# A change to a kernel

A Trainium2 kernel in raw Bass. Each change is traced through the code before it is run; then its result is given, and at the end why.

## The inputs

From the reference program:

~~~python
kernel_name = 'mk_gnn_preln_d4_gnn_r8_f17e12'
~~~

The reference program's inputs, by name, type and shape:

~~~text
x: float32 [256, 768]
src: int32 [4352]
dst: int32 [4352]
edge_type_3: int32 [4352]
edge_type_4: int32 [4352]
L0_gnn_query_embs: float32 [8, 64, 768]
L0_gnn_W_rel1: float32 [3, 768, 768]
L0_gnn_W_root1: float32 [768, 768]
L0_gnn_b1: float32 [768]
L0_gnn_W_rel2: float32 [3, 768, 768]
L0_gnn_W_root2: float32 [768, 768]
L0_gnn_b2: float32 [768]
L0_gnn_Wg: float32 [768, 1536]
L0_gnn_bg: float32 [768]
L0_gnn_Wq: float32 [768, 1536]
L0_gnn_bq: float32 [768]
L1_gnn_W1: float32 [4, 768, 768]
L1_gnn_root1: float32 [768, 768]
L1_gnn_b1: float32 [768]
L1_gnn_W2: float32 [4, 768, 768]
L1_gnn_root2: float32 [768, 768]
L1_gnn_b2: float32 [768]
L1_gnn_W3: float32 [4, 768, 768]
L1_gnn_root3: float32 [768, 768]
L1_gnn_b3: float32 [768]
L2_gnn_W1: float32 [768, 256]
L2_gnn_a_src1: float32 [4, 64]
L2_gnn_a_dst1: float32 [4, 64]
L2_gnn_b1: float32 [256]
L2_gnn_W2: float32 [256, 256]
L2_gnn_a_src2: float32 [1, 256]
L2_gnn_a_dst2: float32 [1, 256]
L2_gnn_b2: float32 [256]
L2_gnn_Wm1: float32 [256, 256]
L2_gnn_bm1: float32 [256]
L2_gnn_Wm2: float32 [256, 768]
L2_gnn_bm2: float32 [768]
L3_gnn_W1: float32 [768, 768]
L3_gnn_a_src1: float32 [8, 96]
L3_gnn_a_dst1: float32 [8, 96]
L3_gnn_b1: float32 [768]
L3_gnn_W2: float32 [768, 768]
L3_gnn_a_src2: float32 [1, 768]
L3_gnn_a_dst2: float32 [1, 768]
L3_gnn_b2: float32 [768]
~~~

## The kernel

This version passes the check below. Parts that the changes do not touch are left out, as marked.

~~~python
from contextlib import ExitStack
import concourse.bass as bass
from concourse import mybir
P = 128
N = 256
NT = N // P
F = 768
KC = F // P
FH = F // 2
E = 4352
EC = E // P
B, L = 8, 64
NB = N // B
LH = L // 2
R3, R4 = 3, 4
PACK = 4608.0
MID = 2048.0
ROUND = 1.5 * 2.0 ** 23
ZU = 2
FOLDED = [s % 5 in (1, 3) and s < KC * B - 2 for s in range(KC * B)]
STEPS = KC * B
NU = 33
NEG = -1.0e30
EPS = 1e-5
SLOPE = 0.2
F32, F32R, BF16 = mybir.dt.float32, mybir.dt.float32r, mybir.dt.bfloat16
I32, I16 = mybir.dt.int32, mybir.dt.int16
ALU, ACT, AX = mybir.AluOpType, mybir.ActivationFunctionType, mybir.AxisListType
C_IOTA, C_P, C_P64, C_P32 = 0, N, N + 1, N + 2
C_ALL = N + 3
SLOTS = 8
PSLOTS = 3
SELK = 8
BIAS_ROWS = 4
GAT = [(4, 64, 0, 256, 0), (1, 256, 512, 768, 256), (8, 96, 1024, 1792, 768), (1, 768, 2560, 3328, 1536)]
GB_M1, GB_M2 = 512, 2304
PIECES = [[(t, h0, min(hn, 4)) for t in range(NT) for h0 in range(0, hn, 4)] for hn, *_ in GAT]
PBASE = [sum(len(p) for p in PIECES[:g]) for g in range(len(GAT))]
PROJ = [(6, 256, 0, 30), (2, 256, 1536, 30), (2, 256, 2048, 30), (2, 768, 2560, 30), (6, 768, 0, 31), (6, 768, 0, 32)]
PTILE = [0, 3, 4, 5, 6, 9, 12]
class Chain:
    def __init__(self, eng, sem):
        self.eng, self.sem, self.n = eng, sem, 0
    def step(self, ins):
        self.n += 1
        ins.then_inc(self.sem, 1)
        self.eng.wait_ge(self.sem, self.n)
def build(nc, x, ei, qT, consts, brows, gbias, gavec, W, out):
    ctx = ExitStack()
    with ctx:
        at = [nc.sbuf_base]
        def place(size):
            o = (at[0] + 31) // 32 * 32
            at[0] = o + size
            return o
        def sb(name, shape, dt, off=None):
            size = 1
            for s in shape[1:]:
                size *= s
            size *= {F32: 4, F32R: 4, I32: 4, BF16: 2, I16: 2}[dt]
            o = place(size) if off is None else off
            return nc.alloc_sbuf_tensor_at(name, shape, dt, offset=o)
        def sem(name):
            return ctx.enter_context(nc.semaphore(name))
        ps = ctx.enter_context(nc.psum_tensor("ps", [P, 8, 512], F32))
# ... lines 66 to 69 left out
        YTh = sb("yt_hi", [P, 2, KC, N], F32R, y_off)
        YTl = sb("yt_lo", [P, 2, KC, N], F32R)
        H = sb("h", [P, NT, F], F32)
        t_off = place(6144)
        qiT = sb("qi_t", [P, KC, N], F32, t_off)
        A3 = sb("a3", [P, NT, R3, N], F32R)
        A4i = sb("a4_i", [P, NT, R4, N], I16)
        deg3 = sb("deg3", [P, R3, N], I16)
        deg4 = sb("deg4", [P, R4, N], I16)
        rinv = sb("rinv", [P, N], F32, t_off)
        X = sb("x", [P, NT, F], F32)
        ident = sb("ident", [P, P], F32)
        ones = sb("ones", [P, P], F32R)
        identb = sb("ident_b", [P, P], BF16)
        SELn = sb("sel_node", [P, 2, 1024], F32R)
        SELl = sb("sel_query", [P, 2, 512], F32R)
        selb = sb("sel_row", [P, SELK, P], F32R)
        Bias = sb("bias", [P, 2 * F], F32R)
        q_off = place(12288)
        qTf = sb("q_t", [P, KC, B * L], F32, q_off)
        z_off = place(36864)
        HG = sb("hg", [P, B // 2, F], F32R, z_off)
        QG = sb("qg", [P, B, F], F32R, z_off + 4 * F * B // 2)
        g_off = place(24576)
        small = sb("small", [P, 128], F32)
        mhalf = sb("mhalf", [P, NT], F32)
        bias_in = sb("bias_in", [BIAS_ROWS, 2 * F], F32, z_off + 12288)
        edge_i = sb("edge_i", [P, 4, EC], I32, t_off)
        edge_f = sb("edge_f", [P, 5, EC], F32, t_off + 16 * EC)
        oh_off = (t_off + 36 * EC + 31) // 32 * 32
        iota = sb("iota", [P, N], BF16, oh_off)
        const_in = sb("const_in", [P, C_ALL], F32, oh_off + 1536)
        OH = sb("onehot_src", [P, SLOTS, N], BF16, g_off)
        V = sb("onehot_dst", [P, SLOTS, 3 * N], BF16, g_off + 2 * SLOTS * N)
        A4t = sb("a4_setup", [P, NT, R4, N], F32R, g_off + 8 * SLOTS * N)
        off_l = sb("offset_l", [P, P], BF16, oh_off + 512)
        off_r = sb("offset_r", [P, FH], BF16, oh_off + 768)
        other = sb("other_count", [P, NT, 3 * N], F32, z_off)
        rest = sb("rest_count", [P, NT, N], F32, z_off + 6144)
        Hh = sb("h_hi", [P, NT, F], F32R, g_off)
        Hl = sb("h_lo", [P, NT, F], F32R, g_off + 6144)
        PR = sb("prod", [P, PSLOTS, 2048], F32, g_off)
        alpha = sb("alpha", [P, NT, F], F32, g_off + 12288)
        tq = sb("tanh_q", [P, NT, F], F32, g_off + 18432)
        A4 = sb("a4", [P, NT, R4, N], F32R, z_off)
        hau = sb("h_aug", [P, 1568], F32, z_off)
        MR = sb("max_rows", [64, N], F32R, z_off + 6400)
        av = sb("a_vec", [P, 4096], F32, z_off + 8192)
        cnt = sb("count", [P, 2, NT, N], F32, z_off + 24576)
        noedge_d = sb("no_edge_dst", [P, 2, NT, N], BF16, z_off + 28672)
        noedge_s = sb("no_edge_src", [P, 2, NT, N], BF16, z_off + 30720)
        looped = sb("looped", [P, NT, N], F32, z_off + 32768)
        AR = sb("logit_rows", [64, 2, N], F32R, z_off + 34816)
        gb = sb("g_bias", [P, 3072], F32, q_off)
        zb = sb("attn", [P, 2, 2048], F32, g_off)
        gtmp = sb("gat_tmp", [P, 2048], F32, g_off + 16384)
        gout = sb("g_out", [P, NT, F], F32, y_off + 6144)
        elu_t = sb("elu_t", [P, NT, F], F32, g_off)
        w_landed = [sem(f"w_landed{j}") for j in range(3)]
        vector_step = sem("vector_step")
        consts_in = sem("consts_in")
        edges_in = sem("edges_in")
        x_in = sem("x_in")
        queries_in = sem("queries_in")
        biases_in = sem("biases_in")
        vectors_in = sem("vectors_in")
        offsets_set = sem("offsets_set")
        selectors_set = sem("selectors_set")
        bias_rows_set = sem("bias_rows_set")
        onehots_ready = sem("onehots_ready")
        onehots_used = sem("onehots_used")
        counts_ready = sem("counts_ready")
        setup_counts_copied = sem("setup_counts_copied")
        degrees_ready = sem("degrees_ready")
        degrees_read = sem("degrees_read")
        query_hi = sem("query_hi")
        query_lo = sem("query_lo")
        qg_hi_ready = sem("qg_hi_ready")
        qg_lo_ready = sem("qg_lo_ready")
        w_hi_ready = sem("w_hi_ready")
        w_lo_ready = sem("w_lo_ready")
        w_used = sem("w_used")
        variance_ready = sem("variance_ready")
        rstd_ready = sem("rstd_ready")
        norm_ready = sem("norm_ready")
        h_ready = sem("h_ready")
        h_hi_ready = sem("h_hi_ready")
        h_lo_ready = sem("h_lo_ready")
        sums_ready = sem("sums_ready")
        sums_scaled = sem("sums_scaled")
        rinv_ready = sem("rinv_ready")
        yt_hi_ready = sem("yt_hi_ready")
        yt_lo_ready = sem("yt_lo_ready")
        out_ready = sem("out_ready")
        a4_ready = sem("a4_ready")
        residual_added = sem("residual_added")
        hg_hi_ready = sem("hg_hi_ready")
        hg_lo_ready = sem("hg_lo_ready")
        gate_args_ready = sem("gate_args_ready")
        sigmoid_ready = sem("sigmoid_ready")
        products_ready = sem("products_ready")
        halves_added = sem("halves_added")
        partial_sums_ready = sem("partial_sums_ready")
        qi_ready = sem("qi_ready")
        qi_hi_ready = sem("qi_hi_ready")
        qi_lo_ready = sem("qi_lo_ready")
        qi_transposed = sem("qi_transposed")
        tanh_ready = sem("tanh_ready")
        alpha_ready = sem("alpha_ready")
        diff_ready = sem("diff_ready")
        alpha_diff_ready = sem("alpha_diff_ready")
        count_matrix_ready = sem("count_matrix_ready")
        count_matrix_transposed = sem("count_matrix_transposed")
        p_h_ready = sem("p_h_ready")
        p_tile_ready = sem("p_tile_ready")
        p_hi_ready = sem("p_hi_ready")
        p_lo_ready = sem("p_lo_ready")
        p_out_ready = sem("p_out_ready")
        g_h_copied = sem("g_h_copied")
        g_dst_products = sem("g_dst_products")
        g_parts_ready = sem("g_parts_ready")
        g_parts_transposed = sem("g_parts_transposed")
        g_part_rows_ready = sem("g_part_rows_ready")
        g_masked_ready = sem("g_masked_ready")
        g_masked_read = sem("g_masked_read")
        g_max_ready = sem("g_max_ready")
        g_max_transposed = sem("g_max_transposed")
        g_max_rows_ready = sem("g_max_rows_ready")
        g_logits_ready = sem("g_logits_ready")
        g_maxima_ready = sem("g_maxima_ready")
        g_leak_ready = sem("g_leak_ready")
        g_leaky_ready = sem("g_leaky_ready")
        g_shifted_ready = sem("g_shifted_ready")
        g_exp_ready = sem("g_exp_ready")
        g_weights_pool = sem("g_weights_pool")
        g_weights_vector = sem("g_weights_vector")
        g_sums_ready = sem("g_sums_ready")
# ... lines 207 to 211 left out
        def nodes(ap):
            return ap.rearrange("(t p) f -> p t f", p=P)
        def two_banks(nt):
            return ps[:, 2 * nt:2 * nt + 2, 0:FH]
        def halves(ap):
            return ap.rearrange("p (h f) -> p h f", h=2)
        def tile3(j):
            return ps[:, 4 + j, :].rearrange("p (k n) -> p k n", k=2)
        def head_views(g):
            hn, c = GAT[g][:2]
            w = hn * N
            hv = hau[:, 0:NT * hn * (c + 1)].rearrange("p (t h c) -> p t h c", t=NT, h=hn)
            return hn, c, w, (w + 511) // 512, hv
        def piece_views(g, u):
            t, h0, n = PIECES[g][u]
            w = n * N
            nb = (w + 511) // 512
            zt = zb[:, t, h0 * N:h0 * N + w].rearrange("p (b n) -> p b n", b=nb)
            return zt, ps[:, 4 + 2 * (u % 2):4 + 2 * (u % 2) + nb, 0:min(512, w)], ps[:, 2 * (u % 2):2 * (u % 2) + nb, 0:min(512, w)]
        def masked_bank(g, t):
            return 4 * (1 - t) if GAT[g][0] * N > 1024 else 2 * t
        def piece_counts(g, u):
            t, h0, n = PIECES[g][u]
            return (zb[:, t, h0 * N:(h0 + n) * N].rearrange("p (h n) -> p h n", h=n),
                    cnt[:, g // 2, t, :].unsqueeze(1).broadcast_to([P, n, N]))
        def wait_out(eng, group, t, U):
            if t == 0:
                eng.wait_ge(out_ready, group + 1)
            else:
                eng.wait_ge(w_used, 3 * U + 3)
        @block.sync
        def _(sp):
            def load_slab(U, j):
                sp.dma_start(Wr[:, j, :], W[U, :, j, :] if isinstance(U, int)
                             else W[bass.DynSlice(U, 1), :, j, :].rearrange("o p f -> p (o f)")).then_inc(w_landed[j], 16)
            sp.dma_start(const_in[:], consts).then_inc(consts_in, 16)
            sp.dma_start(bias_in[:], brows).then_inc(biases_in, 16)
            for j in range(3):
                load_slab(0, j)
            with sp.Fori(1, NU) as U:
                for j in range(3):
                    sp.wait_ge(w_lo_ready, 3 * U + (j - 2))
                    load_slab(U, j)
            for t in range(NT):
                sp.wait_ge(result_ready, t + 1)
                sp.dma_start(nodes(out)[:, t, :], X[:, t, :]).then_inc(stored, 16)
            sp.wait_ge(stored, 16 * NT)
        @block.gpsimd
        def _(pool):
            def w_lo(U):
                for j in range(3):
                    w_lo_slab(U, j)
            def w_lo_slab(U, j):
                pool.wait_ge(w_hi_ready, 3 * U + (j + 1))
                pool.tensor_tensor(Wl[:, j, :], Wr[:, j, :], Wh[:, j, :], ALU.subtract).then_inc(w_lo_ready, 1)
            def w_lo_half(U, j, n):
                pool.wait_ge(w_hi_ready, 3 * U + (j + 1))
                c = slice(n * F, (n + 1) * F)
                ins = pool.tensor_tensor(Wl[:, j, c], Wr[:, j, c], Wh[:, j, c], ALU.subtract)
                if n == 1:
                    ins.then_inc(w_lo_ready, 1)
            def rstd(n):
                pool.wait_ge(variance_ready, n + 1)
                pool.tensor_tensor(small[:, 48:50], small[:, 44:46], mhalf[:], ALU.pow).then_inc(rstd_ready, 1)
            pool.memset(off_l[:], MID / P)
            pool.memset(off_r[:], -PACK)
            pool.memset(mhalf[:], -0.5).then_inc(offsets_set, 1)
            pool.wait_ge(consts_in, 16)
            def equal(out_, count, rest_, col):
                return pool.tensor_scalar(out_, count.broadcast_to(rest_), const_in[:, col:col + 1], None, ALU.is_equal)
            num = const_in[:, C_IOTA:C_IOTA + P]
            pool.tensor_scalar(ones[:], num, 0.0, 1.0, ALU.mult, ALU.add)
            pool.tensor_scalar(Bias[:], num[:, 0:1].broadcast_to([P, 2 * F]), 0.0, None, ALU.mult)
            equal(selb[:], num[:, 0:SELK].unsqueeze(2), [P, SELK, P], C_P32)
            pool.tensor_scalar(ident[:], num, const_in[:, C_P:C_P + 1], None, ALU.is_equal).then_inc(selectors_set, 1)
            w_lo(0)
            rstd(0)
            for b in range(2):
                equal(SELn[:, b, :].rearrange("p (n l) -> p n l", l=LH), num[:, b * NB:(b + 1) * NB].unsqueeze(2),
                      [P, NB, LH], C_P64)
            for h in range(2):
                ins = equal(SELl[:, h, :].rearrange("p (n l) -> p n l", l=LH),
                            num[:, h * LH:(h + 1) * LH].unsqueeze(1), [P, NB // 2, LH], C_P64)
            ins.then_inc(selectors_set, 1)
            w_lo(1)
            with pool.Fori(0, 2) as i:
                for v in range(1, 6):
                    w_lo(7 * i + (1 + v))
                for f in range(KC):
                    for b in range(B):
                        st = f * B + b
                        if f > 0 and b in (2, 3):
                            if f < 4:
                                w_lo_half(7 * i + 7, f - 1, b - 2)
                            else:
                                w_lo_half(7 * i + 8, f - 4, b - 2)
                        if st == STEPS - 1:
                            continue
                        pool.wait_ge(products_ready, ZU * (STEPS * i + (st + 1)))
                        sums = PR[:, st % PSLOTS, 0:1024]
                        ins = pool.tensor_tensor(sums, sums, PR[:, st % PSLOTS, 1024:2048], ALU.add)
                        if FOLDED[st]:
                            ins.then_inc(halves_added, 1)
                            pool.wait_ge(halves_added, sum(FOLDED) * i + sum(FOLDED[:st + 1]))
                            s3 = sums.rearrange("p (n l) -> p n l", l=LH)
                            ins = pool.tensor_tensor(s3[:, :, 0:LH // 2], s3[:, :, 0:LH // 2], s3[:, :, LH // 2:LH], ALU.add)
                        ins.then_inc(partial_sums_ready, 1)
                w_lo_slab(7 * i + 8, 2)
            rstd(1)
            with pool.Fori(0, 3) as i:
                for v in range(5):
                    w_lo(5 * i + (16 + v))
            rstd(2)
            def attention(g):
                hn, c, w, _, hv = head_views(g)
                o_d = GAT[g][3]
                pool.wait_ge(g_h_copied, 2 * g + 2)
                if g > 0:
                    pool.wait_ge(g_sums_ready, 2 * g)
                pool.tensor_tensor(zb[:, 0, 0:NT * hn * c].rearrange("p (t h c) -> p t h c", t=NT, h=hn), hv[:, :, :, 0:c],
                                   av[:, o_d:o_d + hn * c].rearrange("p (h c) -> p h c", h=hn).unsqueeze(1).broadcast_to(
                                       [P, NT, hn, c]), ALU.mult).then_inc(g_dst_products, 1)
                for u in range(len(PIECES[g]) // 2):
                    pool.wait_ge(g_exp_ready, PBASE[g] + u + 1)
                    z3, c3 = piece_counts(g, u)
                    pool.tensor_tensor(z3, z3, c3, ALU.mult).then_inc(g_weights_pool, 1)
            pool.wait_ge(vectors_in, 32)
            attention(0)
            attention(1)
            w_lo_slab(31, 0)
            rstd(3)
            w_lo_slab(31, 1)
            w_lo_slab(31, 2)
            attention(2)
            w_lo(32)
            attention(3)
        @block.scalar
        def _(act):
            def copy(o, i):
                return act.activation(o, i, ACT.Copy)
            def w_hi_slab(U, j, first=False):
                act.wait_ge(w_landed[j], 16 * U + 16)
                if not first:
                    act.wait_ge(w_used, 3 * U + (j - 2))
                copy(Wh[:, j, :], Wr[:, j, :]).then_inc(w_hi_ready, 1)
            def w_hi_piece(U, j, n):
                if n == 0:
                    act.wait_ge(w_landed[j], 16 * U + 16)
                    act.wait_ge(w_used, 3 * U + (j - 2))
                c = slice(n * FH, (n + 1) * FH)
                ins = copy(Wh[:, j, c], Wr[:, j, c])
                if n == 3:
                    ins.then_inc(w_hi_ready, 1)
            def w_hi(U, first=False):
                for j in range(3):
                    w_hi_slab(U, j, first)
            def yt_hi(T, slot, scaled=None):
                for j in range(3):
                    if scaled is None:
                        act.wait_ge(sums_ready, T + (j + 1))
                    else:
                        act.wait_ge(sums_scaled, scaled + (j + 1))
                    copy(YTh[:, slot, 2 * j:2 * j + 2, :], tile3(j)).then_inc(yt_hi_ready, 1)
            def relu_norm(n, h_sem):
                act.wait_ge(norm_ready, 2 * n + 2)
                for t in range(NT):
                    act.activation(H[:, t, :], H[:, t, :], ACT.Relu).then_inc(h_sem, 1)
            def h_hi(n):
                act.wait_ge(h_ready, n)
                for t in range(NT):
                    copy(Hh[:, t, :], H[:, t, :]).then_inc(h_hi_ready, 1)
            act.dma_start(edge_i[:], ei).then_inc(edges_in, 16)
            act.dma_start(qTf[:], qT).then_inc(queries_in, 16)
            act.dma_start(X[:], nodes(x)).then_inc(x_in, 16)
            act.wait_ge(queries_in, 16)
            for t in range(2):
                copy(YTh[:, t, :, :], qTf[:, :, t * N:(t + 1) * N]).then_inc(query_hi, 1)
            w_hi(0, first=True)
            relu_norm(0, h_ready)
            for t in range(2):
                for u in range(NT):
                    if t == 0:
                        act.wait_ge(out_ready, u + 1)
                    else:
                        wait_out(act, 2, u, 0)
                    for g in range(2):
                        copy(halves(QG[0:64, 4 * t + 2 * u + g, :]), ps[64 * g:64 * g + 64, 2 * u:2 * u + 2, 0:FH]
                             ).then_inc(qg_hi_ready, 1)
                if t == 0:
                    act.wait_ge(counts_ready, 1)
                    copy(A4t[:], A4i[:]).then_inc(setup_counts_copied, 1)
                    w_hi_slab(1, 0)
            for j in (1, 2):
                w_hi_slab(1, j)
            with act.Fori(0, 2) as i:
                yt_hi(15 * i, 0)
                h_hi(4 * i + 2)
                for v in range(4):
                    if v < 3:
                        yt_hi(None, (v + 1) % 2, 9 * i + 3 * v)
                    w_hi(7 * i + (2 + v))
                for t in range(NT):
                    wait_out(act, 3 * i + 3, t, 7 * i + 4)
                    act.activation(halves(H[:, t, :]), two_banks(t), ACT.Relu).then_inc(h_ready, 1)
                yt_hi(15 * i + 12, 0)
                w_hi(7 * i + 6)
                def hg_hi(pair):
                    if pair % 2 == 0:
                        wait_out(act, 3 * i + 4, pair // 2, 7 * i + 5)
                    r = 64 * (pair % 2)
                    copy(halves(HG[0:64, pair, :]), ps[r:r + 64, 2 * (pair // 2):2 * (pair // 2) + 2, 0:FH]
                         ).then_inc(hg_hi_ready, 1)
                hg_hi(0)
                hg_hi(1)
                for f in range(KC):
                    for b in range(B):
                        st = f * B + b
                        if st in (1, 3):
                            hg_hi(2 + st // 2)
                        for k in range(2 * ZU):
                            act.wait_ge(gate_args_ready, 2 * ZU * STEPS * i + (2 * ZU * st + k + 1))
                            act.activation(ps[:, 4 + k, :], ps[:, 4 + k, :], ACT.Sigmoid).then_inc(sigmoid_ready, 1)
                            if f > 0 and b < 2 and k % 2 == 1:
                                if f < 4:
                                    w_hi_piece(7 * i + 7, f - 1, 2 * b + k // 2)
                                else:
                                    w_hi_piece(7 * i + 8, f - 4, 2 * b + k // 2)
                        if f > 0 and b == 2:
                            act.wait_ge(qi_ready, STEPS * i + B * f)
                            copy(YTh[:, 1, f - 1, :], qiT[:, f - 1, :]).then_inc(qi_hi_ready, 1)
                act.wait_ge(qi_ready, STEPS * i + STEPS)
                copy(YTh[:, 1, KC - 1, :], qiT[:, KC - 1, :]).then_inc(qi_hi_ready, 1)
                act.wait_ge(qi_transposed, i + 1)
                tflat = ps[:, 4:7, :].rearrange("p b n -> p (b n)")
                for t in range(NT):
                    act.activation(tq[:, t, :], tflat[:, t * F:(t + 1) * F], ACT.Tanh).then_inc(tanh_ready, 1)
                for t in range(NT):
                    wait_out(act, 3 * i + 5, t, 7 * i + 7)
                    act.activation(halves(alpha[:, t, :]), two_banks(t), ACT.Sigmoid).then_inc(alpha_ready, 1)
                w_hi_slab(7 * i + 8, 2)
            act.wait_ge(alpha_diff_ready, 4)
            act.dma_start(av[:], gavec.partition_broadcast(P)).then_inc(vectors_in, 16)
            act.dma_start(gb[:], gbias.partition_broadcast(P)).then_inc(vectors_in, 16)
            copy(A4[:], A4i[:]).then_inc(a4_ready, 1)
            relu_norm(1, h_ready)
            with act.Fori(0, 2) as i:
                yt_hi(15 * i + 30, 0)
                h_hi(2 * i + 12)
                for v in range(5):
                    if v < 4:
                        yt_hi(None, (v + 1) % 2, 12 * i + (18 + 3 * v))
                    w_hi(5 * i + (16 + v))
                for t in range(NT):
                    wait_out(act, i + 9, t, 5 * i + 19)
                    act.activation(halves(H[:, t, :]), two_banks(t), ACT.Relu).then_inc(h_ready, 1)
            yt_hi(60, 0)
            h_hi(16)
            for v in range(5):
                if v < 4:
                    yt_hi(None, (v + 1) % 2, 42 + 3 * v)
                w_hi(26 + v)
            relu_norm(2, p_h_ready)
            def proj_hi(q):
                for j in range(PTILE[q + 1] - PTILE[q]):
                    act.wait_ge(p_tile_ready, PTILE[q] + j + 1)
                    copy(YTh[:, 0, 2 * j:2 * j + 2, :], tile3(j)).then_inc(p_hi_ready, 1)
            def gat(g, q):
                hn, c, _, _, _ = GAT[g]
                hv = hau[:, 0:NT * hn * (c + 1)].rearrange("p (t h c) -> p t h c", t=NT, h=hn)
                for t in range(NT):
                    act.wait_ge(p_out_ready, 2 * q + t + 1)
                    if hn * c == F:
                        src = two_banks(t)
                        if hn == 1:
                            dst = halves(hv[:, t, 0, 0:c])
                            copy(dst, src).then_inc(g_h_copied, 1)
                        else:
                            for u in range(2):
                                ins = copy(hv[:, t, 4 * u:4 * u + 4, 0:c],
                                           ps[:, 2 * t + u, 0:FH].rearrange("p (h c) -> p h c", c=c))
                            ins.then_inc(g_h_copied, 1)
                    else:
                        copy(hv[:, t, :, 0:c], ps[:, 2 * t, 0:hn * c].rearrange("p (h c) -> p h c", c=c)).then_inc(g_h_copied, 1)
                def exponentials(u):
                    act.wait_ge(g_shifted_ready, PBASE[g] + u + 1)
                    z3, _ = piece_counts(g, u)
                    act.activation(z3, z3, ACT.Exp).then_inc(g_exp_ready, 1)
# ... lines 499 to 514 left out
            w_hi(31, first=True)
            relu_norm(3, p_h_ready)
            proj_hi(4)
            gat(2, 4)
# ... lines 519 to 524 left out
        def _(pe):
            def parts(slot, k, t, Wk, cols=((0, 0, FH), (1, FH, FH))):
                out_ = []
                for Y, Wx in ((YTh, Wh), (YTh, Wl), (YTl, Wh)):
                    for bank, c0, w in cols:
                        out_.append((ps[:, 2 * t + bank, 0:w], Y[:, slot, k, t * P:(t + 1) * P], Wk(Wx, c0, w)))
                return out_
            def slab_chunk(k):
                return lambda Wx, c0, w: Wx[:, k // 2, (k % 2) * F + c0:(k % 2) * F + c0 + w]
            def bias_mm(row, slot):
                for t in range(NT):
                    for h in range(2):
                        if isinstance(slot, int):
                            rhs = Bias[:, slot * F + h * FH:slot * F + (h + 1) * FH]
                        else:
                            rhs = Bias[:, bass.DynSlice(slot * F + h * FH, FH)]
                        pe.matmul(ps[:, 2 * t + h, 0:FH], selb[:, row, :], rhs, start=True, stop=False)
            def product(U, slot, ready, bias, last=False, release=True, fresh=False, between=None):
                if bias is not None:
                    bias_mm(*bias)
                def chunks(j, t, end):
                    for k in (2 * j, 2 * j + 1):
                        for n, (o, a, b_) in enumerate(parts(slot, k, t, slab_chunk(k))):
                            mm = pe.matmul(o, a, b_, start=(fresh and k == 0 and n < 2),
                                           stop=(end and k == KC - 1 and n >= 4))
                    return mm
# ... lines 551 to 562 left out
            def transposed(src, sem_, src_ready, count, chunks=KC):
                for t in range(NT):
                    pe.wait_ge(src_ready, count - (1 - t))
                    for j in range(chunks // 2):
                        for kk in range(2):
                            k = 2 * j + kk
                            ins = pe.transpose(ps[:, 4 + j, kk * N + t * P:kk * N + (t + 1) * P],
                                               src[:, t, k * P:(k + 1) * P], ident[:])
                        if t == NT - 1:
                            ins.then_inc(sem_, 1)
            def aggregate(A, r, prev):
                for j in range(3):
                    pe.wait_ge(yt_lo_ready, prev + (j + 1))
                    for kk in range(2):
                        k = 2 * j + kk
                        n = 0
                        for t in range(NT):
                            for Hx in (Hh, Hl):
                                ins = pe.matmul(ps[:, 4 + j, kk * N:(kk + 1) * N], Hx[:, t, k * P:(k + 1) * P],
                                                A[:, t, r, :], start=(n == 0), stop=(n == 3))
                                n += 1
                    ins.then_inc(sums_ready, 1)
            def count_chunk(slot, last, ready):
                pe.wait_ge(onehots_ready, ready)
                for t in range(NT):
                    for u in range(2):
                        ins = pe.matmul(ps[:, 4 + 2 * t + u, 0:FH], OH[:, slot, t * P:(t + 1) * P],
                                        V[:, slot, u * FH:(u + 1) * FH], start=False, stop=last)
                ins.then_inc(onehots_used, 1)
# ... lines 592 to 594 left out
            def count_group(i):
                for u in range(SLOTS):
                    count_chunk(u, False, SLOTS * i + (u + 1))
            with pe.Fori(0, 2) as i:
                count_group(i)
            pe.wait_ge(bias_rows_set, 1)
            pe.wait_ge(query_lo, 1)
            product(0, 0, None, (3, 1), last=True, release=False)
# ... lines 603 to 619 left out
            pe.wait_ge(degrees_read, 1)
            pe.wait_ge(selectors_set, 2)
            with pe.Fori(0, 2) as i:
                T = 15 * i
                U = 7 * i + 1
                transposed(H, sums_ready, h_ready, 4 * i + 2)
                def first_sums():
                    pe.wait_ge(h_lo_ready, 2 * i + 2)
                    aggregate(A3, 0, T)
                pe.wait_ge(qg_lo_ready, 8)
                for v in range(4):
                    product(U + v, v % 2, T + 3 * v, (0, i) if v == 0 else None, last=v == 3,
                            between=first_sums if v == 0 else None)
                    if v < 2:
                        aggregate(A3, v + 1, T + 3 * (v + 1))
                transposed(H, sums_ready, h_ready, 4 * i + 4)
                product(U + 4, 0, T + 12, None, last=True, fresh=True)
                def gate_arguments(f, b, u):
                    k = ZU * (f * B + b) + u
                    if k >= ZU:
                        pe.wait_ge(products_ready, ZU * STEPS * i + (k - 1))
                    for h in range(2):
                        pe.matmul(ps[:, 4 + 2 * u + h, :], HG[:, b // 2, f * P:(f + 1) * P],
                                  SELn[:, b % 2, h * 512:(h + 1) * 512], start=True, stop=False)
                        pe.matmul(ps[:, 4 + 2 * u + h, :], QG[:, b, f * P:(f + 1) * P], SELl[:, u, :],
                                  start=False, stop=True).then_inc(gate_args_ready, 1)
# ... lines 646 to 687 left out
            def layer1(i, last):
                T = 15 * i + 30
                U = 5 * i + 15
                transposed(H, sums_ready, h_ready, 2 * i + 12)
                def first_sums():
                    if not last:
                        pe.wait_ge(a4_ready, 1)
                    pe.wait_ge(h_lo_ready, 2 * i + 6)
                    aggregate(A4, 0, T)
# ... lines 697 to 732 left out
                def bank_of(base, h):
                    return ps[:, base + h // 2, (h % 2) * N:(h % 2 + 1) * N]
# ... lines 735 to 748 left out
                def logits(u):
                    t, h0, n = PIECES[g][u]
                    bank = 4 + 2 * (u % 2)
                    for h in range(0, n, 2):
                        m = min(2, n - h)
                        pe.matmul(ps[:, bank + h // 2, 0:m * N].rearrange("p (h n) -> p h n", h=m),
                                  AR[:, 0, t * P:(t + 1) * P], selb[0:64, h0 + h:h0 + h + m, 0:1].broadcast_to([64, m, N]),
                                  start=True, stop=False)
                        for k in range(h, h + m):
                            ins = pe.matmul(bank_of(bank, k), selb[0:64, h0 + k, :], AR[:, 1, :], start=False,
                                            stop=(k == h + m - 1))
                    ins.then_inc(g_logits_ready, 1)
                def maxima(u):
                    t, h0, n = PIECES[g][u]
                    for k in range(n):
                        o = bank_of(2 * (u % 2), k)
                        pe.matmul(o, selb[0:64, h0 + k, :], MR[:], start=True, stop=False)
                        ins = pe.matmul(o, identb[:], noedge_s[:, loop, t, :], start=False, stop=True)
                    ins.then_inc(g_maxima_ready, 1)
# ... lines 768 to 802 left out
            project(3)
            project(4)
            gat(2)
            project(5)
            gat(3)
        @block.vector
        def _(dve):
            ch = Chain(dve, vector_step)
            TT = dve.tensor_tensor
            def norm_stats(src):
                for t in range(NT):
                    for h in range(2):
                        ins = dve.bn_stats(small[:, 12 * t + 6 * h:12 * t + 6 * h + 6], src[:, t, h * FH:(h + 1) * FH])
                ch.step(ins)
                for t in range(NT):
                    ins = dve.bn_aggr(small[:, 24 + 2 * t:26 + 2 * t],
                                      small[:, 12 * t:12 * t + 12])
                ch.step(ins)
                mv = small[:, 24:28].rearrange("p (t s) -> p t s", t=NT)
                dve.tensor_scalar(small[:, 44:46], mv[:, :, 1], EPS, None, ALU.add).then_inc(variance_ready, 1)
            def norm_apply(src, n):
                dve.wait_ge(rstd_ready, n + 1)
                for t in range(NT):
                    dve.tensor_scalar(H[:, t, :], src[:, t, :], small[:, 24 + 2 * t:25 + 2 * t], small[:, 48 + t:49 + t],
                                      ALU.subtract, ALU.mult).then_inc(norm_ready, 1)
            def h_lo(n):
                for t in range(NT):
                    dve.wait_ge(h_hi_ready, n + (t + 1))
                    TT(Hl[:, t, :], H[:, t, :], Hh[:, t, :], ALU.subtract).then_inc(h_lo_ready, 1)
            def yt_lo_tile(T, slot, j):
                dve.wait_ge(yt_hi_ready, T + (j + 1))
                TT(YTl[:, slot, 2 * j:2 * j + 2, :], tile3(j), YTh[:, slot, 2 * j:2 * j + 2, :],
                   ALU.subtract).then_inc(yt_lo_ready, 1)
            def yt_root(T):
                for j in range(3):
                    yt_lo_tile(T, 0, j)
            def yt_relation(T, slot, deg, r, nth):
                dve.reciprocal(rinv[:], deg[:, r, :]).then_inc(rinv_ready, 1)
                dve.wait_ge(rinv_ready, nth)
                for j in range(4):
                    if j < 3:
                        dve.wait_ge(sums_ready, T + (j + 1))
                        TT(tile3(j), tile3(j), rinv[:].unsqueeze(1).broadcast_to([P, 2, N]),
                           ALU.mult).then_inc(sums_scaled, 1)
                    if j > 0:
                        yt_lo_tile(T, slot, j - 1)
            dve.wait_ge(consts_in, 16)
            dve.tensor_copy(iota[:], const_in[:, C_IOTA:C_IOTA + N])
            dve.wait_ge(edges_in, 16)
            ef = lambda k: edge_f[:, k, :]
            dve.tensor_copy(ef(0), edge_i[:, 0, :])
            ch.step(dve.tensor_copy(ef(1), edge_i[:, 1, :]))
            tmp = small[:, 64:64 + EC]
            for k, col, t0 in ((2, 2, 0), (3, 3, 0), (4, 3, 2)):
                ch.step(dve.tensor_scalar(tmp, edge_i[:, col, :], float(t0 + 1), PACK, ALU.is_equal, ALU.mult))
                ch.step(dve.scalar_tensor_tensor(out=ef(k), in0=edge_i[:, col, :], scalar=float(t0), in1=tmp,
                                                 op0=ALU.is_equal, op1=ALU.add))
            def onehots(c, slot, wait):
                if wait is not None:
                    dve.wait_ge(onehots_used, wait)
                col = lambda k: (edge_f[:, k, c:c + 1] if isinstance(c, int) else edge_f[:, k, bass.DynSlice(c, 1)])
                dve.tensor_scalar(OH[:, slot, :], iota[:], col(0), None, ALU.is_equal)
                for k in range(3):
                    ins = dve.tensor_scalar(V[:, slot, k * N:(k + 1) * N], iota[:], col(1), col(2 + k),
                                            ALU.is_equal, ALU.mult)
                ins.then_inc(onehots_ready, 1)
            for u in range(SLOTS):
                onehots(u, u, None)
            dve.wait_ge(biases_in, 16)
            dve.wait_ge(selectors_set, 1)
            ch.step(dve.tensor_copy(Bias[0:BIAS_ROWS, :], bias_in[:]))
            TT(Bias[32:32 + BIAS_ROWS, :], bias_in[:], Bias[0:BIAS_ROWS, :], ALU.subtract).then_inc(bias_rows_set, 1)
            for t in range(2):
                dve.wait_ge(query_hi, t + 1)
                TT(YTl[:, t, :, :], qTf[:, :, t * N:(t + 1) * N], YTh[:, t, :, :], ALU.subtract).then_inc(query_lo, 1)
            dve.wait_ge(x_in, 16)
            norm_stats(X)
            with dve.Fori(1, EC // SLOTS) as i:
                for u in range(SLOTS):
                    onehots(SLOTS * i + u, u, SLOTS * (i - 1) + (u + 1))
            norm_apply(X, 0)
            def qg_lo(t):
                for k in range(4 * t, 4 * t + 4):
                    u, g = k % 4 // 2, k % 2
                    dve.wait_ge(qg_hi_ready, k + 1)
                    TT(halves(QG[64:128, k, :]), ps[64 * g:64 * g + 64, 2 * u:2 * u + 2, 0:FH], halves(QG[0:64, k, :]),
                       ALU.subtract).then_inc(qg_lo_ready, 1)
            for c in range(EC // SLOTS * SLOTS, EC):
                onehots(c, c % SLOTS, c - SLOTS + 1)
            qg_lo(0)
            dve.wait_ge(onehots_used, EC)
            for t in range(NT):
                dve.tensor_scalar(halves(other[:, t, :]), ps[:, 4 + 2 * t:6 + 2 * t, 0:FH], 1.0 / PACK, -E / PACK / 2,
                                  ALU.mult, ALU.add).then_inc(vector_step, 1)
            ch.n += NT
            dve.wait_ge(vector_step, ch.n)
            ch.step(dve.tensor_scalar(other[:], other[:], ROUND, -ROUND, ALU.add, ALU.add))
            dve.tensor_scalar(A3[:, :, 1, :], other[:, :, 0:N], MID, None, ALU.add)
            for k in range(2):
                dve.tensor_scalar(A4i[:, :, 2 * k + 1, :], other[:, :, (k + 1) * N:(k + 2) * N], MID, None, ALU.add)
            for t in range(NT):
                for k in range(3):
                    lo = k * N
                    while lo < (k + 1) * N:
                        hi = min((k + 1) * N, (lo // FH + 1) * FH)
                        dst = A3[:, t, 0, lo - k * N:hi - k * N] if k == 0 else A4i[:, t, 2 * (k - 1), lo - k * N:hi - k * N]
                        ins = dve.scalar_tensor_tensor(out=dst, in0=other[:, t, lo:hi], scalar=-PACK,
                                                       in1=ps[:, 4 + 2 * t + lo // FH, lo % FH:lo % FH + hi - lo],
                                                       op0=ALU.mult, op1=ALU.add)
                        lo = hi
            ch.step(ins)
            ch.step(TT(rest[:], A4i[:, :, 0, :], A4i[:, :, 1, :], ALU.add))
            for a_, op in ((A4i[:, :, 2, :], ALU.add), (A4i[:, :, 3, :], ALU.add), (A3[:, :, 0, :], ALU.subtract)):
                ch.step(TT(rest[:], rest[:], a_, op))
            TT(A3[:, :, 2, :], rest[:], A3[:, :, 1, :], ALU.subtract).then_inc(counts_ready, 1)
            dve.wait_ge(degrees_ready, 1)
            ch.step(dve.tensor_scalar(deg3[:, 0:2, :], ps[:, 4, :].rearrange("p (r n) -> p r n", r=2), 1.0, None, ALU.max))
            ch.step(dve.tensor_scalar(deg3[:, 2, :], ps[:, 5, 0:N], 1.0, None, ALU.max))
            dve.tensor_scalar(deg4[:].rearrange("p (b r) n -> p b (r n)", b=2), ps[:, 6:8, :], 1.0, None,
                              ALU.max).then_inc(degrees_read, 1)
            dve.wait_ge(degrees_read, 1)
            qg_lo(1)
            with dve.Fori(0, 2) as i:
                T = 15 * i
                yt_root(T)
                h_lo(2 * i)
                for v in range(1, 4):
                    yt_relation(T + 3 * v, v % 2, deg3, v - 1, R3 * i + v)
                yt_root(T + 12)
                def hg_lo(pair):
                    dve.wait_ge(hg_hi_ready, 4 * i + (pair + 1))
                    r = 64 * (pair % 2)
                    TT(halves(HG[64:128, pair, :]), ps[r:r + 64, 2 * (pair // 2):2 * (pair // 2) + 2, 0:FH],
                       halves(HG[0:64, pair, :]), ALU.subtract).then_inc(hg_lo_ready, 1)
                hg_lo(0)
                hg_lo(1)
                def reduce(st):
                    f, b = st // B, st % B
                    dve.wait_ge(partial_sums_ready, (STEPS - 1) * i + (st + 1))
                    dve.tensor_reduce(qiT[:, f, b * NB:(b + 1) * NB], PR[:, st % PSLOTS, 0:1024].rearrange(
                        "p (n l) -> p n l", l=LH)[:, :, 0:LH // 2 if FOLDED[st] else LH],
                                      AX.X, ALU.add).then_inc(qi_ready, 1)
                def qi_lo(f):
                    dve.wait_ge(qi_hi_ready, 6 * i + (f + 1))
                    TT(YTl[:, 1, f, :], qiT[:, f, :], YTh[:, 1, f, :], ALU.subtract).then_inc(qi_lo_ready, 1)
                for st in range(STEPS):
                    f, b = st // B, st % B
                    if st in (1, 3):
                        hg_lo(2 + st // 2)
                    if st >= PSLOTS:
                        dve.wait_ge(qi_ready, STEPS * i + (st - PSLOTS + 1))
                    for u in range(ZU):
                        if u == 1 and st >= 2:
                            reduce(st - 2)
                        dve.wait_ge(sigmoid_ready, 2 * (ZU * STEPS * i + (ZU * st + u + 1)))
                        l0 = b * L + u * LH
                        TT(PR[:, st % PSLOTS, u * 1024:(u + 1) * 1024].rearrange("p (n l) -> p n l", l=LH),
                           ps[:, 4 + 2 * u:6 + 2 * u, :].rearrange("p b (n l) -> p (b n) l", l=LH),
                           qTf[:, f, l0:l0 + LH].unsqueeze(1).broadcast_to([P, NB, LH]), ALU.mult).then_inc(products_ready, 1)
                    if f > 0 and b == 3:
                        qi_lo(f - 1)
                dve.wait_ge(products_ready, ZU * STEPS * (i + 1))
                dve.tensor_reduce(qiT[:, KC - 1, (B - 1) * NB:B * NB], PR[:, (STEPS - 1) % PSLOTS, :].rearrange(
                    "p (u n l) -> p n u l", u=ZU, l=LH), AX.XY, ALU.add).then_inc(qi_ready, 1)
                reduce(STEPS - 2)
                qi_lo(KC - 1)
                for t in range(NT):
                    dve.wait_ge(tanh_ready, 2 * i + (t + 1))
                    TT(tq[:, t, :], tq[:, t, :], H[:, t, :], ALU.subtract).then_inc(diff_ready, 1)
                for t in range(NT):
                    dve.wait_ge(diff_ready, 2 * i + (t + 1))
                    dve.wait_ge(alpha_ready, 2 * i + (t + 1))
                    TT(tq[:, t, :], tq[:, t, :], alpha[:, t, :], ALU.mult).then_inc(alpha_diff_ready, 1)
                for t in range(NT):
                    dve.wait_ge(alpha_diff_ready, 2 * i + (t + 1))
                    TT(H[:, t, :], H[:, t, :], tq[:, t, :], ALU.add).then_inc(h_ready, 1)
            dve.wait_ge(h_ready, 10)
            ch.step(TT(X[:], X[:], H[:], ALU.add))
            norm_stats(X)
            norm_apply(X, 1)
            def layer1(i):
                T = 15 * i + 30
                yt_root(T)
                h_lo(2 * i + 4)
                for v in range(1, 5):
                    if isinstance(i, int) and v == 2:
                        counts_of_all()
                    if isinstance(i, int) and v == 4:
                        attention_counts()
                    yt_relation(T + 3 * v, v % 2, deg4, v - 1, 2 * R3 + (R4 * i + v))
            def counts_of_all():
                ch.step(TT(cnt[:, 1, :, :], A4i[:, :, 0, :], A4i[:, :, 1, :], ALU.add))
                ch.step(TT(cnt[:, 1, :, :], cnt[:, 1, :, :], A4i[:, :, 2, :], ALU.add))
                ch.step(TT(cnt[:, 1, :, :], cnt[:, 1, :, :], A4i[:, :, 3, :], ALU.add))
                ch.step(dve.tensor_copy(cnt[:, 0, :, :], cnt[:, 1, :, :]))
                for t in range(NT):
                    ins = TT(cnt[:, 0, t, t * P:(t + 1) * P], cnt[:, 0, t, t * P:(t + 1) * P], ident[:], ALU.add)
                ins.then_inc(count_matrix_ready, 1)
                dve.wait_ge(count_matrix_ready, 1)
# ... lines 1002 to 1020 left out
            dve.wait_ge(residual_added, 2)
            norm_stats(X)
            norm_apply(X, 2)
            dve.wait_ge(vectors_in, 32)
            def proj_lo(q):
                for j in range(PTILE[q + 1] - PTILE[q]):
                    dve.wait_ge(p_hi_ready, PTILE[q] + j + 1)
                    TT(YTl[:, 0, 2 * j:2 * j + 2, :], tile3(j), YTh[:, 0, 2 * j:2 * j + 2, :],
                       ALU.subtract).then_inc(p_lo_ready, 1)
            def rows_hi_lo(rows, src, hn, done):
                ch.step(dve.tensor_copy(rows[0:hn], src))
                TT(rows[32:32 + hn], src, rows[0:hn], ALU.subtract).then_inc(done, 1)
            def gat(g, last=False):
                hn, c, w, nb, hv = head_views(g)
# ... lines 1035 to 1061 left out
                def leaky(u):
                    zt, z_, _ = piece_views(g, u)
                    dve.wait_ge(g_leak_ready, PBASE[g] + u + 1)
                    TT(zt, zt, z_, ALU.max).then_inc(g_leaky_ready, 1)
# ... lines 1066 to 1069 left out
                for u in pieces:
# ... lines 1071 to 1074 left out
                    dve.wait_ge(g_maxima_ready, PBASE[g] + u + 1)
                    TT(zt, zt, m_, ALU.subtract).then_inc(g_shifted_ready, 1)
                for u in pieces[len(pieces) // 2:]:
                    dve.wait_ge(g_exp_ready, PBASE[g] + u + 1)
# ... lines 1079 to 1098 left out
            def relu_to_h(hc):
                for t in range(NT):
                    dve.tensor_scalar(H[:, t, 0:hc], gout[:, t, 0:hc], 0.0, None, ALU.max).then_inc(p_h_ready, 1)
# ... lines 1102 to 1120 left out
            ch.step(ins)
            norm_stats(X)
            norm_apply(X, 3)
            proj_lo(4)
            gat(2)
# ... lines 1126 to 1137 left out
def kernel(**inputs):
# ... lines 1139 to 1142 left out
    def unit(w):
        return w.reshape(KC, P, F).transpose(1, 0, 2).reshape(P, 3, 2 * F)
# ... lines 1145 to 1179 left out
    args = [nc.dram_tensor(n, v.shape, mybir.dt.from_np(v.dtype), kind="ExternalInput").ap() for n, v in arrays.items()]
    result = nc.dram_tensor("result", (N, F), F32, kind="ExternalOutput").ap()
# ... lines 1182 to 1185 left out
~~~

## The check

Each version is built for the chip and then run in the instruction-level simulator with its race detector on. The run must end, and the outputs must be finite and agree with the reference within bounds. A version can fail by a data race, a semaphore race, a deadlock, NaN or inf, wrong values, a read of memory that it has not written, or a refusal by the build. The simulator fills memory that was never written with NaN and refuses most reads of bytes that still belong to an earlier tile.

## Change 1, to the kernel above

~~~diff
--- before.py
+++ after.py
@@ -135,6 +135,7 @@
         vectors_in = sem("vectors_in")
         offsets_set = sem("offsets_set")
         selectors_set = sem("selectors_set")
+        bias_hi_set = sem("bias_hi_set")
         bias_rows_set = sem("bias_rows_set")
         onehots_ready = sem("onehots_ready")
         onehots_used = sem("onehots_used")
@@ -284,6 +285,9 @@
             pool.tensor_scalar(Bias[:], num[:, 0:1].broadcast_to([P, 2 * F]), 0.0, None, ALU.mult)
             equal(selb[:], num[:, 0:SELK].unsqueeze(2), [P, SELK, P], C_P32)
             pool.tensor_scalar(ident[:], num, const_in[:, C_P:C_P + 1], None, ALU.is_equal).then_inc(selectors_set, 1)
+            pool.wait_ge(bias_hi_set, 1)
+            pool.tensor_tensor(Bias[32:32 + BIAS_ROWS, :], bias_in[:], Bias[0:BIAS_ROWS, :],
+                               ALU.subtract).then_inc(bias_rows_set, 1)
             w_lo(0)
             rstd(0)
             for b in range(2):
@@ -386,8 +390,10 @@
             act.wait_ge(queries_in, 16)
             for t in range(2):
                 copy(YTh[:, t, :, :], qTf[:, :, t * N:(t + 1) * N]).then_inc(query_hi, 1)
+            act.wait_ge(biases_in, 16)
+            act.wait_ge(selectors_set, 1)
+            copy(Bias[0:BIAS_ROWS, :], bias_in[:]).then_inc(bias_hi_set, 1)
             w_hi(0, first=True)
-            relu_norm(0, h_ready)
             for t in range(2):
                 for u in range(NT):
                     if t == 0:
@@ -400,6 +406,7 @@
                 if t == 0:
                     act.wait_ge(counts_ready, 1)
                     copy(A4t[:], A4i[:]).then_inc(setup_counts_copied, 1)
+                    relu_norm(0, h_ready)
                     w_hi_slab(1, 0)
             for j in (1, 2):
                 w_hi_slab(1, j)
@@ -868,19 +875,12 @@
                 ins.then_inc(onehots_ready, 1)
             for u in range(SLOTS):
                 onehots(u, u, None)
-            dve.wait_ge(biases_in, 16)
-            dve.wait_ge(selectors_set, 1)
-            ch.step(dve.tensor_copy(Bias[0:BIAS_ROWS, :], bias_in[:]))
-            TT(Bias[32:32 + BIAS_ROWS, :], bias_in[:], Bias[0:BIAS_ROWS, :], ALU.subtract).then_inc(bias_rows_set, 1)
             for t in range(2):
                 dve.wait_ge(query_hi, t + 1)
                 TT(YTl[:, t, :, :], qTf[:, :, t * N:(t + 1) * N], YTh[:, t, :, :], ALU.subtract).then_inc(query_lo, 1)
-            dve.wait_ge(x_in, 16)
-            norm_stats(X)
             with dve.Fori(1, EC // SLOTS) as i:
                 for u in range(SLOTS):
                     onehots(SLOTS * i + u, u, SLOTS * (i - 1) + (u + 1))
-            norm_apply(X, 0)
             def qg_lo(t):
                 for k in range(4 * t, 4 * t + 4):
                     u, g = k % 4 // 2, k % 2
@@ -915,6 +915,9 @@
             for a_, op in ((A4i[:, :, 2, :], ALU.add), (A4i[:, :, 3, :], ALU.add), (A3[:, :, 0, :], ALU.subtract)):
                 ch.step(TT(rest[:], rest[:], a_, op))
             TT(A3[:, :, 2, :], rest[:], A3[:, :, 1, :], ALU.subtract).then_inc(counts_ready, 1)
+            dve.wait_ge(x_in, 16)
+            norm_stats(X)
+            norm_apply(X, 0)
             dve.wait_ge(degrees_ready, 1)
             ch.step(dve.tensor_scalar(deg3[:, 0:2, :], ps[:, 4, :].rearrange("p (r n) -> p r n", r=2), 1.0, None, ALU.max))
             ch.step(dve.tensor_scalar(deg3[:, 2, :], ps[:, 5, 0:N], 1.0, None, ALU.max))
~~~

### Trace

1. Hunks in order.
- Hunk 1: new semaphore `bias_hi_set`.
- Hunk 2: GpSimd gets `wait_ge(bias_hi_set, 1)` and the subtract into `Bias[32:36]` from `bias_in` and `Bias[0:4]`, incrementing `bias_rows_set`, before `w_lo(0)`.
- Hunk 3: ScalarE gets waits on `biases_in`, `selectors_set` and the copy `Bias[0:4] <- bias_in`, incrementing `bias_hi_set`; `relu_norm(0, h_ready)` leaves its place after `w_hi(0, first=True)`.
- Hunk 4: `relu_norm(0, h_ready)` reappears after the `A4t` copy, before `w_hi_slab(1, 0)`.
- Hunk 5: VectorE loses the two bias waits, the two bias instructions, `wait_ge(x_in, 16)`, `norm_stats(X)`, `norm_apply(X, 0)`.
- Hunk 6: those last three return after the `counts_ready` increment, before `wait_ge(degrees_ready, 1)`.

2. Semaphore count and operands. One more semaphore on about 85 stays below the 256 on the core, of which some are reserved. The ScalarE copy reads F32 SBUF and writes F32R SBUF, on partitions 0 to 3. The GpSimd subtract has SBUF operands only: inputs on partitions 0 to 3, output on 32 to 35, output F32R. Core k serves partitions 16k to 16k+15, so input and output lie in different cores' slices. Does the build or simulator accept that? The Trainium skill does not say; this stays an open risk of refusal.

3. Writers of `Bias` before its reads. GpSimd zeroes all of `Bias` with `tensor_scalar(Bias[:], ..., 0.0, None, ALU.mult)`, two instructions before the one carrying `selectors_set`. ScalarE waits `selectors_set >= 1`, which reaches 1 only from the `ident` instruction (the second increment comes after `rstd(0)`). So the copy into rows 0 to 3 follows the zeroing. The GpSimd subtract waits `bias_hi_set >= 1`, the copy's completion, which itself followed `biases_in >= 16` and `selectors_set >= 1`. That orders the read of `bias_in`, the read of `Bias[0:4]` and the overwrite of the zeroed rows 32 to 35. TensorE's `pe.wait_ge(bias_rows_set, 1)` is met by one increment.

4. Aliases of `bias_in`. It sits at `z_off + 12288`, 6144 bytes long, on partitions 0 to 3; `QG` starts at `z_off + 4 * 768 * 4 = z_off + 12288`. ScalarE's first `QG` copy waits `out_ready >= 1`, from TensorE's product after `bias_rows_set`. Both reads of `bias_in` are finished by then. `other` and `rest` occupy `z_off` to `z_off + 8192` and miss it.

5. A cycle from hunks 2 and 3? ScalarE needs `queries_in`, `biases_in` (DMAs) and `selectors_set` (GpSimd before its new wait). GpSimd then waits on ScalarE's copy, then `w_hi_ready` 1 to 3 from `w_hi(0, first=True)`, which waits only on `w_landed`. Every edge points forward.

6. A cycle from the moved norm? GpSimd's `rstd(0)` waits `variance_ready >= 1`, now after `counts_ready`. `counts_ready` needs `onehots_used >= 34` (EC = 34), `qg_lo(0)` needs `qg_hi_ready` 1 to 4, which need `out_ready` 1 and 2. Those come from `product(0, 0, ...)`, which uses unit 0's `Wh`/`Wl`, done before `rstd(0)`. GpSimd's work behind `rstd(0)` is `SELn`, `SELl`, `selectors_set` 2 and `w_lo(1)`; TensorE waits for `selectors_set >= 2` only after `degrees_read`. `norm_apply(X, 0)` waits `rstd_ready >= 1`, then increments `norm_ready` twice; ScalarE's `relu_norm(0)` waits `norm_ready >= 2` after it has incremented `setup_counts_copied`. The t = 1 `QG` copies come after it, and `qg_lo(1)` after `norm_apply`. TensorE lines 603 to 619 and the waits of `product` are left out. On the printed lines no cycle forms.

7. Waits removed from VectorE. `biases_in` guarded only the bias reads. `selectors_set >= 1` also gave VectorE an order after GpSimd's `ones`, `selb`, `ident` writes. VectorE's later read of `ident` in `counts_of_all` follows `rstd_ready`, incremented by GpSimd after waiting `bias_hi_set`, so that order survives. `x_in` moves with `norm_stats`. The removed `ch.step` lowers `ch.n` by one at trace time, and every wait on `vector_step` is formed from `ch.n`, so the counts agree. The one-hot loop holds no `ch.step`.

8. `mhalf` and `small`. `rstd(0)` reads `mhalf`, set by GpSimd's memset on the same partitions, now with more waits in between. `norm_stats` writes `small[:, 0:28]` and `small[:, 44:46]`; `tmp` is `small[:, 64:98]`. No overlap. `H` comes from `place` and has no alias among the printed names; TensorE reads it after `h_ready >= 2`.

9. PSUM banks 0 to 3 between the first setup product and the next. The t = 0 `QG` copies read banks 0, 1 (u = 0) and 2, 3 (u = 1); `qg_lo(0)` reads the same after `qg_hi_ready`. Neither moved relative to TensorE. Previously ScalarE's wait on `norm_ready` came before these copies and ordered them after VectorE's one-hot loop and query `YTl` subtracts. Does a copy need that? The copies write `QG[0:64, 0:4]`, bytes `z_off + 12288` to `+ 24576`; VectorE's one-hot loop and query subtracts touch `OH`, `V`, `edge_f`, `iota`, `qTf`, `YTh`, `YTl`, none in that range. Within `qg_lo(0)`, k = 0 reads partitions 0 to 63 of banks 0, 1 while ScalarE's second copy reads 64 to 127: different quadrants, which the Trainium skill's "PSUM — Partial Sum Buffer" allows.

10. Lost order around `w_hi_slab(1, 0)` and `Wr`. It waits `w_landed[0] >= 32` and `w_used >= 1`. The load of unit 1 waits `w_lo_ready >= 1` to 3, from `w_lo(0)`, still before `rstd(0)`. `w_lo(1)` needs `w_hi_ready` 4 to 6, still after `relu_norm(0)`; ScalarE reaches slabs 1 and 2 after `wait_out(act, 2, u, 0)`: `out_ready >= 3` and `w_used >= 3`, both from unit 0. These do not depend on unit 1.

11. Neighbours of the moved VectorE block. Before it, the `A3[:, :, 2, :]` write; `bn_stats` reads `X` and shares nothing with it. After it, `norm_apply` writes `H` with no wait on `norm_ready` before the `deg3` instructions, which read banks 4 and 5 and write `deg3`; no shared bytes. On ScalarE, the copy of `A4t` (g_off region) and the Relu on `H` are disjoint, and the Relu waits for both `norm_ready` increments. `qiT`/`rinv` alias `t_off` and are first written in the loop, unchanged.

12. Weighing. Data order closes everywhere on the printed lines, values are unchanged apart from which engine rounds to F32R (hi plus lo still sums to the bias), and no cycle appears. The riskiest new access is GpSimd's subtract reading `Bias[0:4]` and `bias_in` and writing `Bias[32:36]`; its order is closed by `pool.wait_ge(bias_hi_set, 1)`. The remaining doubts are a refusal of the partition shift on GpSimd and a cycle through the unprinted TensorE setup. A pass is expected.

Verdict before the run: it passes the check (chance of passing: 72 in 100).

### Result

The version failed with a data race.

~~~text
RaceCondition: Serialization hazard (Pool instruction with Q7 core 0 writing SBUF partitions 32-47 then Pool instruction with Q7 core 2 writing SBUF partitions 32-47): the earlier instruction is Pool instruction #13 and engine Pool is only synchronized with Pool instructions through #12 when the current instruction issues; two Q7 cores both reading, or both writing, the same 16 SBUF partitions at the same time can corrupt data and hang the Pool engine (seen on trn2 hardware). Make the Pool engine wait for the earlier instruction's completion before it issues the current one.
Earlier instruction:
I-160 :  PL TensorTensor wait:S[bias_hi_set]>=1 out=[dt.float32r@bias_68_set+49152:[[1536, 4], [1, 1536]]] in=[dt.float32@bias_in_74_set:[[1536, 4], [1, 1536]], dt.float32r@bias_68_set:[[1536, 4], [1, 1536]]] op=AluOpType.subtract  update:S[bias_rows_set]++1
Current instruction:
I-162 :  PL TensorTensor wait:S[w_hi_ready]>=1 out=[dt.float32r@w_lo_51_set:[[4608, 128], [1, 1536]]] in=[dt.float32@w_raw_49_set:[[4608, 128], [1, 1536]], dt.float32r@w_hi_50_set:[[4608, 128], [1, 1536]]] op=AluOpType.subtract  update:S[w_lo_ready]++1
~~~

## Trying a fix

The message pairs I-160, GpSimd's subtract into `Bias[32:32 + BIAS_ROWS, :]`, with I-162, the first subtract of `w_lo(0)`. Cores are counted from an operand's start partition, so core 0 writes partitions 32 to 35 in I-160; in I-162, which starts at 0, core 2 writes 32 to 47. I-162 waits only `w_hi_ready >= 1`, which ScalarE raises without waiting for I-160, so Pool is ordered through #12 and not #13. Hunk 2's subtract set this off. The repair must make Pool wait for I-160's completion. `bias_rows_set` already carries it, and a wait directly behind the subtract covers `w_lo(0)` and everything later. Earlier Pool writes are covered by `selectors_set` through `bias_hi_set`; no other printed Pool instruction shifts partitions.

~~~diff
--- before.py
+++ after.py
@@ -289,4 +289,5 @@
             pool.tensor_tensor(Bias[32:32 + BIAS_ROWS, :], bias_in[:], Bias[0:BIAS_ROWS, :],
                                ALU.subtract).then_inc(bias_rows_set, 1)
+            pool.wait_ge(bias_rows_set, 1)
             w_lo(0)
             rstd(0)
~~~

Pool now issues I-162 only after I-160 has completed, so cores 0 and 2 cannot both write partitions 32 to 47. The semaphore has one increment and its count stays 1 for TensorE's wait as well; Pool waits only on an instruction it has already issued, so no cycle arises. The remaining risk is a second fault in the moved norm or in the left-out TensorE setup. The printed orders there close, so a pass is likely. Chance of passing: 89 in 100.

The patched version passed the check.

The run confirms that the added wait closes the reported hazard and that no second fault shows in the whole kernel; the patched version was not run on a chip. The patch cures the fault and keeps every line of change 1. It gives up the overlap between the bias subtract and `w_lo(0)`. The printed lines show no other place to mend.

## Why change 1 failed

The deciding rule comes from the message: two Q7 cores must not both write, or both read, one 16-partition slice at once, here even in different tensors. Before the change the subtract ran on VectorE, and every printed GpSimd instruction covered all 128 partitions, so each core kept to its own slice.

The Trainium skill's "GPSIMD Engine Reference" says consecutive Pool instructions are no barrier between cores. Harm on a chip rests on the message's report of corruption and hangs on trn2.

The trace in hindsight. Step 2 wrote: "input and output lie in different cores' slices", and treated this only as "an open risk of refusal". The GpSimd page warns that a core starts the next instruction while others still write, and the step made no use of that. The build accepted the shift, and the patched version keeps it. Step 2's fixed map of core k to partitions 16k to 16k+15 is false here: the cores are counted from the operand's start partition.

No step asked whether the GpSimd instruction after the new subtract may overlap it. Step 5 looked at what follows for cycles only, and step 11 checked neighbours on VectorE and ScalarE alone. Step 12's "closed by `pool.wait_ge(bias_hi_set, 1)`" orders what precedes the subtract, not what follows.

Step 10's "both from unit 0" rests on unprinted lines and was unproven. Step 8's "TensorE reads it after `h_ready >= 2`" is not exact: `transposed` waits for `count - (1 - t)`, so tile 0 of `H` is read after `h_ready >= 1`; this played no part in the failure.

To carry over. When an instruction with an operand that starts off partition 0 is moved onto GpSimd, check that it has completed before GpSimd issues another instruction in which a different core writes (or reads) a slice that this one writes (or reads), even in other tensors.
